# A change to a kernel

A Trainium2 kernel in raw Bass. Each change is traced through the code before it is run; then its result is given, and at the end why.

## The inputs

From the reference program:

~~~python
kernel_name = 'mk_perceiver_d1_seqx_r8_8704a6'
~~~

The reference program's inputs, by name, type and shape:

~~~text
x: float32 [1, 64, 256]
ctx_2048: float32 [1, 6272, 256]
L0_xattn_Wq: float32 [256, 256]
L0_xattn_Wk: float32 [256, 256]
L0_xattn_Wv: float32 [256, 256]
L0_attn_wq_codes: float32 [256, 2048]
L0_attn_wq_scales: float32 [8, 2048]
L0_attn_bq: float32 [2048]
L0_attn_wk_codes: float32 [256, 2048]
L0_attn_wk_scales: float32 [8, 2048]
L0_attn_bk: float32 [2048]
L0_attn_wv_codes: float32 [256, 2048]
L0_attn_wv_scales: float32 [8, 2048]
L0_attn_bv: float32 [2048]
L0_attn_wo_codes: float32 [2048, 256]
L0_attn_wo_scales: float32 [64, 256]
L0_attn_bo: float32 [256]
L0_ffn_gate_w: float32 [8, 256]
L0_ffn_gate_bias: float32 [8]
L0_ffn_shared_gw: float32 [704, 256]
L0_ffn_shared_dw: float32 [256, 352]
L0_ffn_up_w: float32 [8, 352, 256]
L0_ffn_down_w: float32 [8, 256, 176]
~~~

## The kernel

This version passes the check below. Parts that the changes do not touch are left out, as marked.

~~~python
from contextlib import ExitStack
import concourse.bass as bass
from concourse import mybir
F32 = mybir.dt.float32
F32R = mybir.dt.float32r
F16 = mybir.dt.float16
U32 = mybir.dt.uint32
ACT = mybir.ActivationFunctionType
ALU = mybir.AluOpType
AX_X = mybir.AxisListType.X
P = 128
N = 64
D = 256
DC = D // P
M = 6272
T = M // P
XH, XD = 32, 8
PAIRS = XH // 2
TERMS = 3
ROWS = TERMS * XD
RT = P // 2
PR = 2 * ROWS
KC = PAIRS * RT // P
VW = 2 * XD + 1
CT = 32
CG = P // CT
HALF = N * XH // 2
SH, SD = 16, 128
HJ = SH // 2
HB = HJ // 2
FEAT = SH * SD
QB = 32
WS = 1024
RING = 2
NSL = DC * FEAT // WS
NB = D // QB
NQKV = 3 * NSL
UNITS = 4 * NSL
E, TOPK, H, HS = 8, 2, 176, 352
HC = H // 2
NR = E // 2 + 1
U = 8
PROJ, KV, TR, PV = 5, 4, 3, -1
FIRST, LAST = -(PROJ + 1), T - PV
HEAD = KV
LOOP0 = 1 - PV
ITERS = (T - PROJ - 1 - LOOP0) // U
LOOP1 = LOOP0 + ITERS * U
LAG = 7
DEQ0, DEQ = 3, 3
LN_EPS, RMS_EPS = 1e-5, 1e-6
class Tile:
    def __init__(self, i, c):
        self.i, self.c = i, c
    def ahead(self, k):
        return Tile(self.i, self.c + k)
    def exists(self):
        return self.i is not None or 0 <= self.c < T
    def slot(self, n):
        return self.c % n
    def count(self, per=1, plus=0):
        at = per * self.c + plus
        if self.i is None:
            return at if at > 0 else None
        return self.i * (U * per) + at
    def landed(self):
        n = (self.c // 4 + 1) * 16
        return n if self.i is None else self.i * (16 * U // 4) + n
def steps(engine, body, after):
    for c in range(FIRST, LOOP0):
        body(Tile(None, c))
        if c in after:
            after[c]()
    with engine.Fori(0, ITERS) as i:
        for j in range(U):
            body(Tile(i, LOOP0 + j))
    for c in range(LOOP1, LAST + 1):
        body(Tile(None, c))
def wait(engine, semaphore, count):
    if count is not None:
        engine.wait_ge(semaphore, count)
def perceiver(nc, x, ctx_t, xwq, xwkv, codes, scales, wo_scales, qkv_bias, bo, gate_w, gate_bias,
              up_w, down_w, eye, expert_ids, pair_heads, out):
    with ExitStack() as stack:
        def sb(name, shape, dt=F32):
            return stack.enter_context(nc.sbuf_tensor(name, shape, dt))
        def sem(name):
            return stack.enter_context(nc.semaphore(name))
        once = {}
        def ready(name):
            if name not in once:
                once[name] = sem(name)
            return once[name]
# ... lines 94 to 97 left out
        eps_rms = sb("eps_rms", [P, 1])
# ... lines 99 to 101 left out
        wkv_hi = sb("wkv_hi", [P, DC, 2 * D], F32R)
        wkv_lo = sb("wkv_lo", [P, DC, 2 * D], F32R)
        w_all = sb("w_all", [P, 4 * NSL, WS])
        s_ring = sb("s_ring", [P, RING, WS])
        bias_t = sb("bias_t", [SD, 3, SH])
        bo_sb = sb("bo_sb", [N, D])
        gate_sb = sb("gate_sb", [P, DC, E])
        gb_sb = sb("gb_sb", [P, E])
        up_sb = sb("up_sb", [P, DC, NR, 2, 2 * H])
        dn_sb = sb("dn_sb", [HC, NR, 2, 2, D])
        ctx_f = sb("ctx_f", [P, 4, DC, P])
        ctx_hi = sb("ctx_hi", [P, 2, DC, P], F32R)
        ctx_lo = sb("ctx_lo", [P, 2, DC, P], F32R)
        k_sq = sb("k_sq", [P, 2, D])
        k_ss = sb("k_ss", [P, 2, XH])
        k_ln = sb("k_ln", [P, 2, XH])
        k_r = sb("k_r", [P, 2, XH])
        k_n = sb("k_n", [P, 2, D])
        k12 = sb("k12", [P, 4, PAIRS, RT], F16)
        v_flat = sb("v_flat", [P, 8 * PAIRS * VW])
        v_sb = v_flat[:].rearrange("p (s r v) -> p s r v", s=8, r=PAIRS)
        kT = sb("kT", [P, 4, KC, P], F16)
        q_blk = sb("q_blk", [P, KC, 2, N], F16)
        blk_mask = sb("blk_mask", [P, 2])
        zeros = sb("zeros", [P, 512], F16)
        room = sb("room", [P, 4 * HALF])
        probs = room[:, 0:4 * HALF].rearrange("p (s h n) -> p s h n", s=2, h=2)
# ... lines 129 to 162 left out
        g_sum = sb("g_sum", [P, 2])
        g_we = sb("g_we", [P, E // 2])
        sig, act_g, hid = (room[:, k * NR * H:(k + 1) * NR * H].rearrange("p (r n) -> p r n", n=H) for k in range(3))
        heT = room[0:HC, 3 * NR * H:3 * NR * H + 2 * NR * P].rearrange("p (r s m) -> p r s m", r=NR, s=2)
        ps = stack.enter_context(nc.psum_tensor("ps", [P, 8, 512], F32))
        ps_scores = [ps[:, 0:2, :], ps[:, 2:4, :]]
        ps_kv = [ps[:, 4, :], ps[:, 5, :]]
        ps_o = ps[:, 6, :]
        ps_oT = ps[0:N, 0:2, :].rearrange("p s (r v) -> p s r v", v=CT)
        ps_qk = [[ps[:, 0, :], ps[:, 2, :]], [ps[:, 1, :], ps[:, 3, :]]]
        ps_qkT = [[ps[:, 6, :], ps[:, 0, :]], [ps[:, 7, :], ps[:, 1, :]]]
        ps_v = [ps[:, 4, :], ps[:, 5, :]]
        ps_s = [ps[:, 2 + s, 0:2 * P] for s in range(2)]
        ps_pT = [ps[:, 6 + s, 0:2 * P] for s in range(2)]
        ps_oTh = [[ps[:, 2 * s + b, 0:HB * N].rearrange("p (j n) -> p j n", n=N) for b in range(2)] for s in range(2)]
        ps_wo, ps_down = ps[:, 7, 0:D], ps[:, 6, 0:D]
        ctx_in = [sem(f"ctx_in{k}") for k in range(4)]
        ctx_hi_done, ctx_lo_done = sem("ctx_hi_done"), sem("ctx_lo_done")
        kv_mm, sq_done, ss_done = sem("kv_mm"), sem("sq_done"), sem("ss_done")
        ln_done, r_done, kn_done = sem("ln_done"), sem("r_done"), sem("kn_done")
        k1_done, k2_done, v_done = sem("k1_done"), sem("k2_done"), sem("v_done")
        keys_in = [sem(f"keys_in{k}") for k in range(4)]
        scores_mm, exp_done, pv_done = sem("scores_mm"), sem("exp_done"), sem("pv_done")
        codes_in = [sem(f"codes_in{k}") for k in range(RING)]
        scales_in = [sem(f"scales_in{k}") for k in range(RING)]
# ... lines 188 to 196 left out
        def key_parts(tile):
            return k12[:, tile.slot(4), :, 0:PR].rearrange("p r (h a d) -> p r h a d", h=2, a=TERMS)
        def key_part(tile, a):
            return key_parts(tile)[:, :, :, a, :]
        block = stack.enter_context(nc.Block())
        @block.sync
        def _(sp):
            sp.dma_start(x_sb[:], x).then_inc(ready("x_in"), 16)
            sp.dma_start(wkv_f[:, 1], xwkv[:, 1]).then_inc(ready("wkv_in1"), 16)
            def load(t):
                if t >= 4:
                    sp.wait_ge(ctx_hi_done, t - 3)
                    sp.wait_ge(ctx_lo_done, t - 3)
                sp.dma_start(ctx_f[:, t % 4], ctx_t[t]).then_inc(ctx_in[t % 4], 16)
            def turn(t):
                sp.wait_ge(k2_done, t + 1)
                if t >= 4:
                    sp.wait_ge(scores_mm, 2 * t - 6)
                rows = k12[:, t % 4].rearrange("p r w -> p (r w)")
                sp.dma_start_transpose(kT[:, t % 4], rows).then_inc(keys_in[t % 4], 16)
            def load_codes(u):
                sp.dma_start(w_all[:, u], codes[:, u]).then_inc(codes_in[u % RING], 16)
            def load_scales(u):
                sp.wait_ge(ring_free[u % RING], u // RING + 1)
                if u < NQKV:
                    sp.dma_start(s_ring[:, u % RING, 0:512], scales[u].unsqueeze(0).to_broadcast(
                        [P // NB, NB, 512])).then_inc(scales_in[u % RING], 16)
                else:
                    sp.dma_start(s_ring[:, u % RING], wo_scales[u - NQKV].unsqueeze(0).to_broadcast(
                        [QB, P // QB, WS])).then_inc(scales_in[u % RING], 16)
            def load_round(r):
                sp.dma_start(up_sb[:, :, r], up_w[:, :, r]).then_inc(ready("up_in"), 16)
                sp.dma_start(dn_sb[:, r], down_w[:, r]).then_inc(ready("down_in"), 16)
            small = ((bias_t[:], qkv_bias), (bo_sb[:], bo.to_broadcast([N, D])), (gate_sb[:], gate_w),
                     (gb_sb[:], gate_bias.to_broadcast([P, E])), (iota[:], expert_ids))
            sp.dma_start(wq_sb[:], xwq).then_inc(ready("wq_in"), 16)
            load(1)
            sp.dma_start(blk_mask[:], pair_heads).then_inc(ready("mask_in"), 16)
            for t in range(2, T + LAG):
                if t >= LAG:
# ... lines 237 to 243 left out
                    load_scales(u)
                if 2 <= t < 2 + len(small):
                    dst, src = small[t - 2]
                    sp.dma_start(dst, src).then_inc(ready("small_in"), 16)
            for r in range(NR):
                load_round(r)
            sp.wait_ge(ready("y"), 1)
            sp.dma_start(out, x_sb[:]).then_inc(ready("out_written"), 16)
            sp.wait_ge(ready("out_written"), 16)
        @block.gpsimd
        def _(pool):
            pool.memset(zeros[:], 0.0).then_inc(ready("zeros"), 1)
            pool.memset(q_room[:, :, PR:RT], 0.0).then_inc(ready("pads"), 1)
            pool.memset(k12[:, :, :, PR:RT], 0.0).then_inc(ready("pads"), 1)
            pool.memset(v_sb[:, :, :, VW - 1], 1.0).then_inc(ready("v_ones"), 1)
            for k in range(RING):
                pool.memset(s_ring[0:1, k, 0:1], 0.0).then_inc(ring_free[k], 1)
            pool.wait_ge(ready("eye_in"), 16)
            nc.gpsimd.tensor_copy(ident16[:], ident[:]).then_inc(ready("ident16"), 1)
            def dequantise(u):
                pool.wait_ge(codes_in[u % RING], (u // RING + 1) * 16)
                pool.wait_ge(scales_in[u % RING], (u // RING + 1) * 16)
                if u < NQKV:
                    w = w_all[:, u].rearrange("p (c n) -> p c n", c=DC)
                    s = s_ring[:, u % RING, 0:512].unsqueeze(1).to_broadcast([P, DC, 512])
                else:
                    w, s = w_all[:, u], s_ring[:, u % RING]
                nc.gpsimd.tensor_tensor(w, w, s, ALU.mult).then_inc(ring_free[u % RING], 1)
            for c in range(FIRST, LAST + 1):
                t = Tile(None, c)
                split, keys = t.ahead(PROJ + 1), t.ahead(TR)
                if split.exists():
                    wait(pool, ctx_hi_done, split.count(plus=1))
                    nc.gpsimd.tensor_tensor(ctx_lo[:, split.slot(2)], ctx_f[:, split.slot(4)],
                                            ctx_hi[:, split.slot(2)].bitcast(F32),
                                            ALU.subtract).then_inc(ctx_lo_done, 1)
                if keys.exists():
                    wait(pool, k1_done, keys.count(plus=1))
                    nc.gpsimd.tensor_tensor(
                        key_part(keys, 2),
                        k_n[:, keys.slot(2)].rearrange("p (r h d) -> p r h d", h=2, d=XD),
                        key_part(keys, 0), ALU.subtract).then_inc(k2_done, 1)
                u, piece = divmod(c - DEQ0, DEQ)
                if 0 <= u < UNITS and piece == 0:
                    dequantise(u)
        def layernorm_act(act, name):
            act.wait_ge(ready(name + "_stats"), 2)
            nc.scalar.activation(rs[:, 0:1], mv[:, 1:2], ACT.Ln, bias=eps_ln[0:N]).then_inc(ready(name + "_ln"), 1)
            act.wait_ge(ready(name + "_ln"), 1)
            nc.scalar.activation(rs[:, 1:2], rs[:, 0:1], ACT.Exp, scale=-0.5).then_inc(ready(name + "_r"), 1)
        @block.scalar
        def _(act):
            nc.scalar.preload_act_table_set("natural_log_exp_and_others")
            act.dma_start(wkv_f[:, 0], xwkv[:, 0]).then_inc(ready("wkv_in0"), 16)
            act.dma_start(ident[:], eye).then_inc(ready("eye_in"), 16)
            act.dma_start(ctx_f[:, 0], ctx_t[0]).then_inc(ctx_in[0], 16)
            act.wait_ge(ready("eps_set"), 2)
            layernorm_act(act, "ln1")
            def rounded_weights(c):
                act.wait_ge(ready(f"wkv_in{c}"), 16)
                nc.scalar.activation(wkv_hi[:, c], wkv_f[:, c], ACT.Copy).then_inc(ready(f"wkv_hi{c}"), 1)
            rounded_weights(0)
            act.wait_ge(ctx_in[0], 16)
            nc.scalar.activation(ctx_hi[:, 0], ctx_f[:, 0], ACT.Copy).then_inc(ctx_hi_done, 1)
            rounded_weights(1)
            def queries_copied():
                act.wait_ge(ready("q_mm"), 1)
                nc.scalar.activation(q_f[:], ps[0:N, 0, 0:D], ACT.Copy).then_inc(ready("q_copied"), 1)
                act.wait_ge(ready("q_copied"), 1)
                nc.scalar.activation(q_sq[:], q_f[:], ACT.Square).then_inc(ready("q_sq"), 1)
            def queries_rms():
                act.wait_ge(ready("q_ss"), 1)
                nc.scalar.activation(q_ss[:, 1], q_ss[:, 0], ACT.Ln, bias=eps_rms[0:N],
                                     scale=1.0 / XD).then_inc(ready("q_ln"), 1)
                act.wait_ge(ready("q_ln"), 1)
                nc.scalar.activation(q_ss[:, 2], q_ss[:, 1], ACT.Exp, scale=-0.5).then_inc(ready("q_r"), 1)
            def exps(t, half):
                wait(act, scores_mm, t.count(2, half + 1))
                wait(act, pv_done, t.count(2, half - 3))
                nc.scalar.activation(probs[:, t.slot(2), half], ps_scores[half].rearrange("p b n -> p (b n)"),
                                     ACT.Exp).then_inc(exp_done, 1)
            def step(t):
                if t.exists():
                    exps(t, 0)
                r = t.ahead(KV)
                if r.exists():
                    a = r.slot(2)
                    wait(act, kv_mm, r.count(plus=1))
                    wait(act, ss_done, r.count(plus=-1))
                    nc.scalar.activation(k_sq[:, a], ps_kv[a][:, 0:D], ACT.Square).then_inc(sq_done, 1)
                if r.i is None and 0 <= r.c < HEAD:
                    nc.scalar.activation(v_sb[:, r.slot(8), :, 0:2 * XD], ps_kv[r.slot(2)][:, D:2 * D].rearrange("p (r v) -> p r v", v=2 * XD),
                                         ACT.Copy).then_inc(v_done, 1)
                if t.exists():
                    exps(t, 1)
                if r.exists():
                    wait(act, ss_done, r.count(plus=1))
                    nc.scalar.activation(k_ln[:, a], k_ss[:, a], ACT.Ln, bias=eps_rms[:],
                                         scale=1.0 / XD).then_inc(ln_done, 1)
                    wait(act, ln_done, r.count(plus=1))
                    wait(act, kn_done, r.count(plus=-1))
                    nc.scalar.activation(k_r[:, a], k_ln[:, a], ACT.Exp, scale=-0.5).then_inc(r_done, 1)
            steps(act, step, {-4: queries_copied, -3: queries_rms})
            layernorm_act(act, "ln2")
            for s in range(2):
                act.wait_ge(qk_mm, 2 * s + 1)
                nc.scalar.activation(qk_sb[:, 0, s], ps_qk[0][s], ACT.Copy).then_inc(q_out, 1)
                act.wait_ge(qk_mm, 2 * s + 2)
                nc.scalar.activation(qk_sb[:, 1, s], ps_qk[1][s], ACT.Copy).then_inc(k_out, 1)
            for s in range(2):
                pairs = slice(2 * s, 2 * s + 2)
                act.wait_ge(att_shifted, s + 1)
                nc.scalar.activation(s_p[:, pairs], s_p[:, pairs], ACT.Exp, scale=float(SD) ** -0.5).then_inc(att_exp, 1)
                act.wait_ge(v_mm, s + 1)
                nc.scalar.activation(v_tok[:, s * 512:(s + 1) * 512], ps_v[s], ACT.Copy).then_inc(v_out, 1)
                act.wait_ge(pT_mm, s + 1)
                nc.scalar.activation(pT[:, pairs], ps_pT[s].rearrange("p (i m) -> p i m", m=P),
                                     ACT.Copy).then_inc(pT_out, 1)
            layernorm_act(act, "ln3")
            act.wait_ge(ready("gate_mm"), 1)
            nc.scalar.activation(g_sc[:], ps[:, 6, 0:E], ACT.Sigmoid).then_inc(ready("gate_scores"), 1)
            def hidden_out(r):
                act.wait_ge(hT_mm, r + 1)
                nc.scalar.activation(heT[:, r], ps[0:HC, r, 0:2 * P].rearrange("p (s m) -> p s m", s=2),
                                     ACT.Copy).then_inc(hT_out, 1)
            for r in range(NR):
                act.wait_ge(up_mm, r + 1)
                nc.scalar.activation(sig[:, r], ps[:, r, 0:H], ACT.Sigmoid).then_inc(sig_done, 1)
                if r >= 2:
                    hidden_out(r - 2)
# ... lines 374 to 396 left out
        def _(dve):
# ... lines 398 to 401 left out
            for c in range(DC):
                dve.wait_ge(ready(f"wkv_hi{c}"), 1)
                nc.vector.tensor_tensor(wkv_lo[:, c], wkv_f[:, c], wkv_hi[:, c].bitcast(F32), ALU.subtract).then_inc(
                    ready(f"wkv_lo{c}"), 1)
            dve.wait_ge(ready("ln1_hT_mm"), 1)
            nc.vector.tensor_copy(hT[:], ps[:, 5, 0:DC * N].rearrange("p (c n) -> p c n", c=DC)).then_inc(
                ready("ln1_hT"), 1)
            qn = q_n[:].rearrange("p (h d) -> p h d", d=XD)
            qp = q_n[:].rearrange("p (r h d) -> p r h d", h=2, d=XD)
            def queries_squared():
                dve.wait_ge(ready("q_sq"), 1)
                nc.vector.tensor_reduce(q_ss[:, 0], q_sq[:].rearrange("p (h d) -> p h d", d=XD), AX_X,
                                        ALU.add).then_inc(ready("q_ss"), 1)
            def queries_split():
                dve.wait_ge(ready("q_r"), 1)
                nc.vector.scalar_tensor_tensor(
                    qn, q_f[:].rearrange("p (h d) -> p h d", d=XD), float(XD) ** -0.5,
                    q_ss[:, 2].unsqueeze(2).to_broadcast([N, XH, XD]), ALU.mult, ALU.mult).then_inc(
                    ready("q_n"), 1)
                dve.wait_ge(ready("q_n"), 1)
                for a in (0, 2):
                    nc.vector.tensor_copy(q_parts[:, :, :, a, :], qp).then_inc(ready("q_parts"), 1)
                dve.wait_ge(ready("q_parts"), 2)
                nc.vector.tensor_tensor(q_parts[:, :, :, 1, :], qp, q_parts[:, :, :, 0, :],
                                        ALU.subtract).then_inc(ready("q_parts"), 1)
            def queries_placed():
                dve.wait_ge(ready("qT_mm"), 1)
                dve.wait_ge(ready("mask_in"), 16)
                q_t = ps[:, 1, :].bitcast(F16)[:, 0:KC * N].rearrange("p (c n) -> p c n", c=KC)
                for s in range(2):
                    nc.vector.tensor_scalar(q_blk[:, :, s], q_t, blk_mask[:, s:s + 1], None,
                                            ALU.mult).then_inc(ready("q_blk"), 1)
            def split_context(t):
                split = t.ahead(PROJ + 1)
                if split.i is None and split.c == 0:
                    return
                if split.exists():
                    a = split.slot(4)
                    n = (split.c // 4 + 1) * 16
                    dve.wait_ge(ctx_in[a], n if split.i is None else split.i * (16 * U // 4) + n)
                    if split.i is None and split.c == 1:
                        dve.wait_ge(ctx_hi_done, 1)
                    wait(dve, kv_mm, split.count(plus=-1))
                    nc.vector.tensor_copy(ctx_hi[:, split.slot(2)], ctx_f[:, a]).then_inc(ctx_hi_done, 1)
            def keys_summed(r):
                wait(dve, sq_done, r.count(plus=1))
                wait(dve, ln_done, r.count(plus=-1))
                nc.vector.tensor_reduce(k_ss[:, r.slot(2)], k_sq[:, r.slot(2)].rearrange(
                    "p (h d) -> p h d", d=XD), AX_X, ALU.add).then_inc(ss_done, 1)
            def values_copied(r):
                wait(dve, kv_mm, r.count(plus=1))
                wait(dve, pv_done, r.count(2, -10))
                if r.i is None and r.c == HEAD:
                    dve.wait_ge(v_done, HEAD)
                nc.vector.tensor_copy(
                    v_sb[:, r.slot(8), :, 0:2 * XD],
                    ps_kv[r.slot(2)][:, D:2 * D].rearrange("p (r v) -> p r v", v=2 * XD)).then_inc(v_done, 1)
            def keys_scaled(r):
                kn = k_n[:, r.slot(2)].rearrange("p (h d) -> p h d", d=XD)
                wait(dve, r_done, r.count(plus=1))
                wait(dve, k2_done, r.count(plus=-1))
                nc.vector.tensor_tensor(
                    kn, ps_kv[r.slot(2)][:, 0:D].rearrange("p (h d) -> p h d", d=XD),
                    k_r[:, r.slot(2)].unsqueeze(2).to_broadcast([P, XH, XD]), ALU.mult).then_inc(kn_done, 1)
                wait(dve, kn_done, r.count(plus=1))
                back = r.ahead(-4)
                if back.exists():
                    dve.wait_ge(keys_in[back.slot(4)], back.landed())
                pairs = k_n[:, r.slot(2)].rearrange("p (r h d) -> p r h d", h=2, d=XD)
                nc.vector.tensor_copy(key_parts(r)[:, :, :, 0:2, :], pairs.unsqueeze(3).to_broadcast(
                    [P, PAIRS, 2, 2, XD])).then_inc(k1_done, 1)
            def step(t):
                r = t.ahead(KV)
                if r.i is None and r.c < HEAD:
                    if r.exists():
                        keys_summed(r)
                    split_context(t)
                    if r.exists():
                        keys_scaled(r)
                else:
                    split_context(t)
                    if r.exists():
                        keys_summed(r)
                        values_copied(r)
                        keys_scaled(r)
            steps(dve, step, {-4: queries_squared, -3: queries_split, -2: queries_placed})
            dve.wait_ge(pv_done, 2 * T)
            nc.vector.tensor_copy(o_sb[:], ps_o).then_inc(ready("o_sb"), 1)
            dve.wait_ge(ready("oT_cross"), 1)
            nc.vector.reciprocal(o_den[:], ps_oT[:, :, :, VW - 1]).then_inc(ready("o_den"), 1)
            dve.wait_ge(ready("o_den"), 1)
            for h in range(2):
                nc.vector.tensor_tensor(
                    o_cat[:, :, h, :], ps_oT[:, h, :, h * XD:(h + 1) * XD],
                    o_den[:, h].unsqueeze(2).to_broadcast([N, PAIRS, XD]), ALU.mult).then_inc(ready("o_cat"), 1)
            dve.wait_ge(ready("o_cat"), 2)
            nc.vector.tensor_tensor(x1[:], x_sb[:], o_cat[:].rearrange("p r h d -> p (r h d)"), ALU.add).then_inc(
# ... lines 499 to 503 left out
            dve.wait_ge(ready("ln2_hT_mm"), 1)
            nc.vector.tensor_copy(hT[:], ps[:, 5, 0:DC * N].rearrange("p (c n) -> p c n", c=DC)).then_inc(
                ready("ln2_hT"), 1)
            def turned(w, s, turned_mm):
                dve.wait_ge(turned_mm, s + 1)
                heads = slice(s * HB, (s + 1) * HB)
                nc.vector.tensor_tensor(
                    qkT[:, w, heads], ps_qkT[w][s].rearrange("p (j b n) -> p j b n", j=HB, b=2),
                    bias_t[:, w].rearrange("p (b j) -> p j b", b=2)[:, heads].unsqueeze(3).to_broadcast([SD, HB, 2, N]),
                    ALU.add).then_inc(biased, 1)
            def shifted(s):
                sc = ps_s[s].rearrange("p (i b k) -> p i b k", i=2, b=2)
                pairs = slice(2 * s, 2 * s + 2)
                dve.wait_ge(att_mm, s + 1)
                nc.vector.tensor_reduce(s_max[:, pairs], sc, AX_X, ALU.max).then_inc(att_max, 1)
                dve.wait_ge(att_max, s + 1)
                nc.vector.tensor_tensor(s_p[:, pairs], sc, s_max[:, pairs].unsqueeze(3).to_broadcast([P, 2, 2, N]),
                                        ALU.subtract).then_inc(att_shifted, 1)
            def normalised(s):
                pairs = slice(2 * s, 2 * s + 2)
                dve.wait_ge(att_exp, s + 1)
                nc.vector.tensor_reduce(s_sum[:, pairs], s_p[:, pairs], AX_X, ALU.add).then_inc(att_sum, 1)
                dve.wait_ge(att_sum, s + 1)
                nc.vector.reciprocal(s_inv[:, pairs], s_sum[:, pairs]).then_inc(att_inv, 1)
                dve.wait_ge(att_inv, s + 1)
                nc.vector.tensor_tensor(s_p[:, pairs], s_p[:, pairs], s_inv[:, pairs].unsqueeze(3).to_broadcast(
                    [P, 2, 2, N]), ALU.mult).then_inc(att_p, 1)
            def values_out(s):
                heads = slice(s * HB, (s + 1) * HB)
                dve.wait_ge(oT_mm, s + 1)
                for b in range(2):
                    nc.vector.tensor_tensor(
                        oT[:, b, heads], ps_oTh[s][b],
                        bias_t[:, 2, b * HJ + s * HB:b * HJ + (s + 1) * HB].unsqueeze(2).to_broadcast([SD, HB, N]),
                        ALU.add).then_inc(oT_out, 1)
# ... lines 539 to 560 left out
            def link(i):
                route[0] += 1
                i.then_inc(r, 1)
                dve.wait_ge(r, route[0])
# ... lines 565 to 593 left out
        def _(pe):
            def transpose_h(name):
                pe.wait_ge(ready(name + "_h"), 1)
                for c in range(DC):
                    last = nc.tensor.transpose(ps[:, 5, c * N:(c + 1) * N], h_sb[:, c * P:(c + 1) * P],
                                               ident[0:N, 0:N])
                last.then_inc(ready(name + "_hT_mm"), 1)
            def keep_busy(n):
                for _ in range(n):
                    nc.tensor.matmul(ps[:, 3, :], zeros[:, 0:P], zeros[:], start=True, stop=True, skip_group_check=True)
            def contract(dst, rhs, **flags):
                for c in range(DC):
                    last = nc.tensor.matmul(dst, hT[:, c, :], rhs(c), start=(c == 0), stop=(c == DC - 1))
                return last
# ... lines 608 to 612 left out
            def queries_mm():
                pe.wait_ge(ready("wq_in"), 16)
                pe.wait_ge(ready("ln1_hT"), 1)
                contract(ps[0:N, 0, 0:D], lambda c: wq_sb[:, c, :]).then_inc(ready("q_mm"), 1)
            def queries_turned():
# ... lines 618 to 624 left out
                last.then_inc(ready("qT_mm"), 1)
            def scores(t, half):
                if half == 0:
                    if t.i is None and t.c == 0:
                        pe.wait_ge(ready("q_blk"), 2)
                        pe.wait_ge(ready("v_ones"), 1)
                    pe.wait_ge(keys_in[t.slot(4)], t.landed())
                wait(pe, exp_done, t.count(2, half - 1))
                for k in range(PAIRS // 2):
                    r = half * PAIRS // 2 + k
                    e, at = k % 2, k // 2 * P
                    rows = slice(e * RT, e * RT + PR)
                    last = nc.tensor.matmul(ps_scores[half][:, e, at:at + P], kT[rows, t.slot(4), r // 2],
                                            q_blk[rows, r // 2].rearrange("p h n -> p (h n)"), start=(k < 2),
                                            stop=(k >= PAIRS // 2 - 2), skip_group_check=True)
                last.then_inc(scores_mm, 1)
            def values(t, half):
                wait(pe, exp_done, t.count(2, half + 1))
                if half == 0:
                    wait(pe, v_done, t.count(plus=1))
                for k in range(PAIRS // 2):
                    r = half * PAIRS // 2 + k
                    j, g = r % CG, r // CG
                    at = k % 2 * 512 + k // 2 * P
                    last = nc.tensor.matmul(ps_o[CT * j:CT * j + VW, g * P:(g + 1) * P], v_sb[:, t.slot(8), r],
                                            probs[:, t.slot(2), half, at:at + P], start=False,
                                            stop=False, skip_group_check=True)
                last.then_inc(pv_done, 1)
            def step(t):
                pv, kv = t.ahead(PV), t.ahead(PROJ)
                for half in range(2):
                    if t.exists():
                        scores(t, half)
                for half in range(2):
                    if pv.exists():
                        values(pv, half)
                if kv.exists():
                    wait(pe, ctx_hi_done, kv.count(plus=1))
                    wait(pe, v_done, kv.count(plus=-1))
                    wait(pe, kn_done, kv.count(plus=-1))
                    a = kv.slot(2)
                    for c in range(DC):
                        if kv.i is None and kv.c == 0:
                            pe.wait_ge(ready(f"wkv_hi{c}"), 1)
                        nc.tensor.matmul(ps_kv[a], ctx_hi[:, a, c], wkv_hi[:, c], start=(c == 0), stop=False)
                        if kv.i is None and kv.c == 0:
                            pe.wait_ge(ready(f"wkv_lo{c}"), 1)
                        nc.tensor.matmul(ps_kv[a], ctx_hi[:, a, c], wkv_lo[:, c], start=False, stop=False)
                    wait(pe, ctx_lo_done, kv.count(plus=1))
                    for c in range(DC):
                        last = nc.tensor.matmul(ps_kv[a], ctx_lo[:, a, c], wkv_hi[:, c], start=False, stop=(c == DC - 1))
                    last.then_inc(kv_mm, 1)
            steps(pe, step, {-5: queries_mm, -2: queries_turned})
            pe.wait_ge(ready("o_sb"), 1)
            for h in range(2):
                for g in range(CG):
                    at = g * P + h * N
                    last = nc.tensor.transpose(ps[0:N, h, g * P:(g + 1) * P], o_sb[:, at:at + N], ident[:])
            last.then_inc(ready("oT_cross"), 1)
# ... lines 684 to 688 left out
            def project(dst, w, s):
                for c in range(DC):
                    for b in range(2):
                        last = nc.tensor.matmul(dst[b * N:(b + 1) * N], hT[:, c, :],
                                                w_all[:, 3 * (2 * b + s) + w, c * 512:(c + 1) * 512],
                                                start=(c == 0), stop=(c == DC - 1), skip_group_check=True)
                return last
            def turn_heads(w, s, copied, done):
                pe.wait_ge(copied, s + 1)
                for j in range(HB):
                    last = nc.tensor.transpose(ps_qkT[w][s][:, j * P:(j + 1) * P],
                                               qk_sb[:, w, s, j * SD:(j + 1) * SD], ident[:])
                last.then_inc(done, 1)
# ... lines 702 to 710 left out
            def turn_probs(s):
                pe.wait_ge(att_p, s + 1)
                for i in range(2):
                    last = nc.tensor.transpose(ps_pT[s][:, i * P:(i + 1) * P],
                                               s_p[:, 2 * s + i].rearrange("p b k -> p (b k)"), ident[:])
                last.then_inc(pT_mm, 1)
# ... lines 717 to 727 left out
            def join_heads(s):
                pe.wait_ge(oT_out, 2 * s + 2)
                for j in range(s * HB, (s + 1) * HB):
                    for b in range(2):
                        last = nc.tensor.matmul(ps_wo[b * N:(b + 1) * N], oT[:, b, j], wo[:, b * HJ + j],
                                                start=(j == 0), stop=(j == HJ - 1), skip_group_check=True)
                return last
# ... lines 735 to 763 left out
            def go_up(r):
                for c in range(DC):
                    for a in range(2):
                        last = nc.tensor.matmul(ps[a * N:(a + 1) * N, r, 0:2 * H], hT[:, c, :], up_sb[:, c, r, a],
                                                start=(c == 0), stop=(c == DC - 1), skip_group_check=True)
                last.then_inc(up_mm, 1)
            def turn_hidden(r):
                pe.wait_ge(hid_done, r + 1)
                for s in range(2):
                    last = nc.tensor.transpose(ps[0:HC, r, s * P:(s + 1) * P], hid[:, r, s * HC:(s + 1) * HC], ident[:])
                last.then_inc(hT_mm, 1)
            def go_down(r):
                pe.wait_ge(hT_out, r + 1)
                for s in range(2):
                    for a in range(2):
                        last = nc.tensor.matmul(ps_down[a * N:(a + 1) * N], heT[:, r, s, a * N:(a + 1) * N],
                                                dn_sb[:, r, a, s], start=(r == 0 and s == 0),
                                                stop=(r == NR - 1 and s == 1), skip_group_check=True)
                return last
# ... lines 783 to 795 left out
def kernel(x, ctx_2048, L0_xattn_Wq, L0_xattn_Wk, L0_xattn_Wv, L0_attn_wq_codes, L0_attn_wq_scales,
# ... lines 797 to 803 left out
    def rows(w):
        w = np.asarray(w)
        return w.reshape(NB, DC, P // NB, w.shape[1]).transpose(2, 0, 1, 3).reshape(P, DC, w.shape[1])
    wkv = np.concatenate([np.asarray(L0_xattn_Wk), np.asarray(L0_xattn_Wv)])
    wkv = wkv.reshape(XH, XD, 2, D).transpose(2, 0, 1, 3).reshape(2 * D, D)
    def v_cols(w):
        w = np.asarray(w)
        return w.reshape(-1, SH, P // QB, QB).transpose(0, 1, 3, 2).reshape(w.shape)
# ... lines 812 to 826 left out
    arrays = {
# ... lines 828 to 843 left out
        "expert_ids": np.tile(np.arange(E, dtype=np.float32), (P, 1)),
# ... lines 845 to 848 left out
    args = [nc.dram_tensor(n, a.shape, mybir.dt.from_np(a.dtype), kind="ExternalInput").ap()
            for n, a in arrays.items()]
    out = nc.dram_tensor("out", (N, D), F32, kind="ExternalOutput").ap()
# ... lines 852 to 855 left out
~~~

## The check

Each version is built for the chip and then run in the instruction-level simulator with its race detector on. The run must end, and the outputs must be finite and agree with the reference within bounds. A version can fail by a data race, a semaphore race, a deadlock, NaN or inf, wrong values, a read of memory that it has not written, or a refusal by the build. The simulator fills memory that was never written with NaN and refuses most reads of bytes that still belong to an earlier tile.

## Change 1, to the kernel above

~~~diff
--- before.py
+++ after.py
@@ -39,15 +39,16 @@
 E, TOPK, H, HS = 8, 2, 176, 352
 HC = H // 2
 NR = E // 2 + 1
-U = 8
-PROJ, KV, TR, PV = 5, 4, 3, -1
-FIRST, LAST = -(PROJ + 1), T - PV
-HEAD = KV
-LOOP0 = 1 - PV
-ITERS = (T - PROJ - 1 - LOOP0) // U
+U = 12
+SPLIT, PROJ, KV, TR = 9, 7, 6, 4
+FIRST, LAST = -SPLIT, T
+HEAD = 6
+LOOP0 = 4
+ITERS = (T - SPLIT - LOOP0) // U
 LOOP1 = LOOP0 + ITERS * U
-LAG = 7
-DEQ0, DEQ = 3, 3
+LAG = 9
+DEQ0, DEQ = 2, 3
+BANKS, VALUES = 3, 12
 LN_EPS, RMS_EPS = 1e-5, 1e-6
 class Tile:
     def __init__(self, i, c):
@@ -58,6 +59,17 @@
         return self.i is not None or 0 <= self.c < T
     def slot(self, n):
         return self.c % n
+    def is_odd(self):
+        return self.c % 2 == 1
+    def is_first(self, n):
+        return self.i is None and self.c < n
+    def batch(self, plus=0):
+        if self.i is None and self.c < 2:
+            return self.c + 1 + plus if self.c + 1 + plus > 0 else None
+        at = self.c // 2 + 2 + plus
+        if self.i is None:
+            return at if at > 0 else None
+        return self.i * (U // 2) + at
     def count(self, per=1, plus=0):
         at = per * self.c + plus
         if self.i is None:
@@ -108,18 +120,18 @@
         gate_sb = sb("gate_sb", [P, DC, E])
         gb_sb = sb("gb_sb", [P, E])
         up_sb = sb("up_sb", [P, DC, NR, 2, 2 * H])
-        dn_sb = sb("dn_sb", [HC, NR, 2, 2, D])
         ctx_f = sb("ctx_f", [P, 4, DC, P])
-        ctx_hi = sb("ctx_hi", [P, 2, DC, P], F32R)
-        ctx_lo = sb("ctx_lo", [P, 2, DC, P], F32R)
+        ctx_hi = sb("ctx_hi", [P, 4, DC, P], F32R)
+        ctx_lo = sb("ctx_lo", [P, 4, DC, P], F32R)
         k_sq = sb("k_sq", [P, 2, D])
-        k_ss = sb("k_ss", [P, 2, XH])
-        k_ln = sb("k_ln", [P, 2, XH])
-        k_r = sb("k_r", [P, 2, XH])
-        k_n = sb("k_n", [P, 2, D])
+        k_ss = sb("k_ss", [P, 2, 2, XH])
+        k_ln = sb("k_ln", [P, 2, 2, XH])
+        k_r = sb("k_r", [P, 2, 2, XH])
+        k_n = sb("k_n", [P, 4, D])
         k12 = sb("k12", [P, 4, PAIRS, RT], F16)
-        v_flat = sb("v_flat", [P, 8 * PAIRS * VW])
-        v_sb = v_flat[:].rearrange("p (s r v) -> p s r v", s=8, r=PAIRS)
+        late = sb("late", [P, NR * 4 * D])
+        dn_sb = late[0:HC, :].rearrange("p (r a s d) -> p r a s d", r=NR, a=2, s=2)
+        v_sb = late[:, 0:VALUES * PAIRS * VW].rearrange("p (s r v) -> p s r v", s=VALUES, r=PAIRS)
         kT = sb("kT", [P, 4, KC, P], F16)
         q_blk = sb("q_blk", [P, KC, 2, N], F16)
         blk_mask = sb("blk_mask", [P, 2])
@@ -166,7 +178,7 @@
         heT = room[0:HC, 3 * NR * H:3 * NR * H + 2 * NR * P].rearrange("p (r s m) -> p r s m", r=NR, s=2)
         ps = stack.enter_context(nc.psum_tensor("ps", [P, 8, 512], F32))
         ps_scores = [ps[:, 0:2, :], ps[:, 2:4, :]]
-        ps_kv = [ps[:, 4, :], ps[:, 5, :]]
+        ps_kv = [ps[:, 4, :], ps[:, 5, :], ps[:, 7, :]]
         ps_o = ps[:, 6, :]
         ps_oT = ps[0:N, 0:2, :].rearrange("p s (r v) -> p s r v", v=CT)
         ps_qk = [[ps[:, 0, :], ps[:, 2, :]], [ps[:, 1, :], ps[:, 3, :]]]
@@ -178,6 +190,7 @@
         ps_wo, ps_down = ps[:, 7, 0:D], ps[:, 6, 0:D]
         ctx_in = [sem(f"ctx_in{k}") for k in range(4)]
         ctx_hi_done, ctx_lo_done = sem("ctx_hi_done"), sem("ctx_lo_done")
+        half_mm = sem("half_mm")
         kv_mm, sq_done, ss_done = sem("kv_mm"), sem("sq_done"), sem("ss_done")
         ln_done, r_done, kn_done = sem("ln_done"), sem("r_done"), sem("kn_done")
         k1_done, k2_done, v_done = sem("k1_done"), sem("k2_done"), sem("v_done")
@@ -226,6 +239,7 @@
                         [QB, P // QB, WS])).then_inc(scales_in[u % RING], 16)
             def load_round(r):
                 sp.dma_start(up_sb[:, :, r], up_w[:, :, r]).then_inc(ready("up_in"), 16)
+            def load_down(r):
                 sp.dma_start(dn_sb[:, r], down_w[:, r]).then_inc(ready("down_in"), 16)
             small = ((bias_t[:], qkv_bias), (bo_sb[:], bo.to_broadcast([N, D])), (gate_sb[:], gate_w),
                      (gb_sb[:], gate_bias.to_broadcast([P, E])), (iota[:], expert_ids))
@@ -247,6 +261,9 @@
                     sp.dma_start(dst, src).then_inc(ready("small_in"), 16)
             for r in range(NR):
                 load_round(r)
+            sp.wait_ge(pv_done, 2 * T)
+            for r in range(NR):
+                load_down(r)
             sp.wait_ge(ready("y"), 1)
             sp.dma_start(out, x_sb[:]).then_inc(ready("out_written"), 16)
             sp.wait_ge(ready("out_written"), 16)
@@ -271,17 +288,17 @@
                 nc.gpsimd.tensor_tensor(w, w, s, ALU.mult).then_inc(ring_free[u % RING], 1)
             for c in range(FIRST, LAST + 1):
                 t = Tile(None, c)
-                split, keys = t.ahead(PROJ + 1), t.ahead(TR)
+                split, keys = t.ahead(SPLIT), t.ahead(TR)
                 if split.exists():
                     wait(pool, ctx_hi_done, split.count(plus=1))
-                    nc.gpsimd.tensor_tensor(ctx_lo[:, split.slot(2)], ctx_f[:, split.slot(4)],
-                                            ctx_hi[:, split.slot(2)].bitcast(F32),
+                    nc.gpsimd.tensor_tensor(ctx_lo[:, split.slot(4)], ctx_f[:, split.slot(4)],
+                                            ctx_hi[:, split.slot(4)].bitcast(F32),
                                             ALU.subtract).then_inc(ctx_lo_done, 1)
                 if keys.exists():
                     wait(pool, k1_done, keys.count(plus=1))
                     nc.gpsimd.tensor_tensor(
                         key_part(keys, 2),
-                        k_n[:, keys.slot(2)].rearrange("p (r h d) -> p r h d", h=2, d=XD),
+                        k_n[:, keys.slot(4)].rearrange("p (r h d) -> p r h d", h=2, d=XD),
                         key_part(keys, 0), ALU.subtract).then_inc(k2_done, 1)
                 u, piece = divmod(c - DEQ0, DEQ)
                 if 0 <= u < UNITS and piece == 0:
@@ -322,28 +339,43 @@
                 wait(act, pv_done, t.count(2, half - 3))
                 nc.scalar.activation(probs[:, t.slot(2), half], ps_scores[half].rearrange("p b n -> p (b n)"),
                                      ACT.Exp).then_inc(exp_done, 1)
+            def squares(r):
+                wait(act, kv_mm, r.count(plus=1))
+                wait(act, ss_done, r.count(plus=-1))
+                nc.scalar.activation(k_sq[:, r.slot(2)], ps_kv[r.slot(BANKS)][:, 0:D], ACT.Square).then_inc(sq_done, 1)
+            def values_first(r):
+                nc.scalar.activation(
+                    v_sb[:, r.slot(VALUES), :, 0:2 * XD],
+                    ps_kv[r.slot(BANKS)][:, D:2 * D].rearrange("p (r v) -> p r v", v=2 * XD),
+                    ACT.Copy).then_inc(v_done, 1)
+            def keys_rms(r, first, last):
+                a = r.slot(4) // 2
+                wait(act, ss_done, r.count(plus=1))
+                nc.scalar.activation(k_ln[:, a, first:last + 1], k_ss[:, a, first:last + 1], ACT.Ln, bias=eps_rms[:],
+                                     scale=1.0 / XD).then_inc(ln_done, 1)
+                wait(act, ln_done, r.batch())
+                wait(act, kn_done, r.count(plus=-3 - last))
+                nc.scalar.activation(k_r[:, a, first:last + 1], k_ln[:, a, first:last + 1], ACT.Exp,
+                                     scale=-0.5).then_inc(r_done, 1)
             def step(t):
+                r = t.ahead(KV)
                 if t.exists():
                     exps(t, 0)
-                r = t.ahead(KV)
-                if r.exists():
-                    a = r.slot(2)
-                    wait(act, kv_mm, r.count(plus=1))
-                    wait(act, ss_done, r.count(plus=-1))
-                    nc.scalar.activation(k_sq[:, a], ps_kv[a][:, 0:D], ACT.Square).then_inc(sq_done, 1)
-                if r.i is None and 0 <= r.c < HEAD:
-                    nc.scalar.activation(v_sb[:, r.slot(8), :, 0:2 * XD], ps_kv[r.slot(2)][:, D:2 * D].rearrange("p (r v) -> p r v", v=2 * XD),
-                                         ACT.Copy).then_inc(v_done, 1)
-                if t.exists():
+                if t.exists() and not t.is_odd():
                     exps(t, 1)
                 if r.exists():
-                    wait(act, ss_done, r.count(plus=1))
-                    nc.scalar.activation(k_ln[:, a], k_ss[:, a], ACT.Ln, bias=eps_rms[:],
-                                         scale=1.0 / XD).then_inc(ln_done, 1)
-                    wait(act, ln_done, r.count(plus=1))
-                    wait(act, kn_done, r.count(plus=-1))
-                    nc.scalar.activation(k_r[:, a], k_ln[:, a], ACT.Exp, scale=-0.5).then_inc(r_done, 1)
-            steps(act, step, {-4: queries_copied, -3: queries_rms})
+                    squares(r)
+                    if r.is_first(HEAD):
+                        values_first(r)
+                if t.exists() and t.is_odd():
+                    exps(t, 1)
+                if r.exists() and r.is_first(2):
+                    keys_rms(r, r.c, r.c)
+                elif r.exists() and r.is_odd():
+                    keys_rms(r, 0, 1)
+                elif r.i is None and r.c == T - 1:
+                    keys_rms(r, 0, 0)
+            steps(act, step, {-6: queries_copied, -5: queries_rms})
             layernorm_act(act, "ln2")
             for s in range(2):
                 act.wait_ge(qk_mm, 2 * s + 1)
@@ -432,59 +464,63 @@
                     nc.vector.tensor_scalar(q_blk[:, :, s], q_t, blk_mask[:, s:s + 1], None,
                                             ALU.mult).then_inc(ready("q_blk"), 1)
             def split_context(t):
-                split = t.ahead(PROJ + 1)
+                split = t.ahead(SPLIT)
                 if split.i is None and split.c == 0:
                     return
                 if split.exists():
                     a = split.slot(4)
-                    n = (split.c // 4 + 1) * 16
-                    dve.wait_ge(ctx_in[a], n if split.i is None else split.i * (16 * U // 4) + n)
+                    dve.wait_ge(ctx_in[a], split.landed())
                     if split.i is None and split.c == 1:
                         dve.wait_ge(ctx_hi_done, 1)
-                    wait(dve, kv_mm, split.count(plus=-1))
-                    nc.vector.tensor_copy(ctx_hi[:, split.slot(2)], ctx_f[:, a]).then_inc(ctx_hi_done, 1)
+                    wait(dve, kv_mm, split.count(plus=-3))
+                    nc.vector.tensor_copy(ctx_hi[:, a], ctx_f[:, a]).then_inc(ctx_hi_done, 1)
             def keys_summed(r):
                 wait(dve, sq_done, r.count(plus=1))
-                wait(dve, ln_done, r.count(plus=-1))
-                nc.vector.tensor_reduce(k_ss[:, r.slot(2)], k_sq[:, r.slot(2)].rearrange(
+                wait(dve, ln_done, r.batch(-2))
+                nc.vector.tensor_reduce(k_ss[:, r.slot(4) // 2, r.slot(2)], k_sq[:, r.slot(2)].rearrange(
                     "p (h d) -> p h d", d=XD), AX_X, ALU.add).then_inc(ss_done, 1)
             def values_copied(r):
                 wait(dve, kv_mm, r.count(plus=1))
-                wait(dve, pv_done, r.count(2, -10))
+                wait(dve, pv_done, r.count(2, -16))
                 if r.i is None and r.c == HEAD:
                     dve.wait_ge(v_done, HEAD)
                 nc.vector.tensor_copy(
-                    v_sb[:, r.slot(8), :, 0:2 * XD],
-                    ps_kv[r.slot(2)][:, D:2 * D].rearrange("p (r v) -> p r v", v=2 * XD)).then_inc(v_done, 1)
+                    v_sb[:, r.slot(VALUES), :, 0:2 * XD],
+                    ps_kv[r.slot(BANKS)][:, D:2 * D].rearrange("p (r v) -> p r v", v=2 * XD)).then_inc(v_done, 1)
             def keys_scaled(r):
-                kn = k_n[:, r.slot(2)].rearrange("p (h d) -> p h d", d=XD)
-                wait(dve, r_done, r.count(plus=1))
-                wait(dve, k2_done, r.count(plus=-1))
+                kn = k_n[:, r.slot(4)].rearrange("p (h d) -> p h d", d=XD)
+                wait(dve, r_done, r.batch())
+                wait(dve, k2_done, r.count(plus=-3))
                 nc.vector.tensor_tensor(
-                    kn, ps_kv[r.slot(2)][:, 0:D].rearrange("p (h d) -> p h d", d=XD),
-                    k_r[:, r.slot(2)].unsqueeze(2).to_broadcast([P, XH, XD]), ALU.mult).then_inc(kn_done, 1)
+                    kn, ps_kv[r.slot(BANKS)][:, 0:D].rearrange("p (h d) -> p h d", d=XD),
+                    k_r[:, r.slot(4) // 2, r.slot(2)].unsqueeze(2).to_broadcast([P, XH, XD]),
+                    ALU.mult).then_inc(kn_done, 1)
+            def keys_rounded(r):
                 wait(dve, kn_done, r.count(plus=1))
                 back = r.ahead(-4)
                 if back.exists():
                     dve.wait_ge(keys_in[back.slot(4)], back.landed())
-                pairs = k_n[:, r.slot(2)].rearrange("p (r h d) -> p r h d", h=2, d=XD)
+                pairs = k_n[:, r.slot(4)].rearrange("p (r h d) -> p r h d", h=2, d=XD)
                 nc.vector.tensor_copy(key_parts(r)[:, :, :, 0:2, :], pairs.unsqueeze(3).to_broadcast(
                     [P, PAIRS, 2, 2, XD])).then_inc(k1_done, 1)
             def step(t):
                 r = t.ahead(KV)
-                if r.i is None and r.c < HEAD:
-                    if r.exists():
-                        keys_summed(r)
+                if r.exists() and r.is_first(HEAD):
+                    keys_summed(r)
                     split_context(t)
-                    if r.exists():
-                        keys_scaled(r)
                 else:
                     split_context(t)
                     if r.exists():
                         keys_summed(r)
                         values_copied(r)
-                        keys_scaled(r)
-            steps(dve, step, {-4: queries_squared, -3: queries_split, -2: queries_placed})
+                if r.exists() and (r.is_first(2) or (r.i is None and r.c == T - 1)):
+                    keys_scaled(r)
+                    keys_rounded(r)
+                elif r.exists() and r.is_odd():
+                    for k in (r.ahead(-1), r):
+                        keys_scaled(k)
+                        keys_rounded(k)
+            steps(dve, step, {-6: queries_squared, -5: queries_split, -4: queries_placed})
             dve.wait_ge(pv_done, 2 * T)
             nc.vector.tensor_copy(o_sb[:], ps_o).then_inc(ready("o_sb"), 1)
             dve.wait_ge(ready("oT_cross"), 1)
@@ -646,35 +682,63 @@
                     r = half * PAIRS // 2 + k
                     j, g = r % CG, r // CG
                     at = k % 2 * 512 + k // 2 * P
-                    last = nc.tensor.matmul(ps_o[CT * j:CT * j + VW, g * P:(g + 1) * P], v_sb[:, t.slot(8), r],
+                    last = nc.tensor.matmul(ps_o[CT * j:CT * j + VW, g * P:(g + 1) * P], v_sb[:, t.slot(VALUES), r],
                                             probs[:, t.slot(2), half, at:at + P], start=False,
                                             stop=False, skip_group_check=True)
                 last.then_inc(pv_done, 1)
+            def project_first(j):
+                for c in range(DC):
+                    pe.wait_ge(ctx_hi_done, 1)
+                    pe.wait_ge(ready(f"wkv_hi{c}"), 1)
+                    nc.tensor.matmul(ps_kv[0], ctx_hi[:, 0, c], wkv_hi[:, c], start=(c == 0), stop=False)
+                    pe.wait_ge(ready(f"wkv_lo{c}"), 1)
+                    nc.tensor.matmul(ps_kv[0], ctx_hi[:, 0, c], wkv_lo[:, c], start=False, stop=False)
+                pe.wait_ge(ctx_lo_done, 1)
+                for c in range(DC):
+                    last = nc.tensor.matmul(ps_kv[0], ctx_lo[:, 0, c], wkv_hi[:, c], start=False, stop=(c == DC - 1))
+                last.then_inc(kv_mm, 1)
+            top, low = slice(0, P // 2), slice(P // 2, P)
+            def project_halves(j):
+                upper, lower = j, j.ahead(-1)
+                if lower.i is None and lower.c == 0:
+                    lower = Tile(None, -1)
+                if upper.exists():
+                    wait(pe, ctx_hi_done, upper.count(plus=1))
+                    wait(pe, ctx_lo_done, upper.count(plus=1))
+                    wait(pe, v_done, upper.count(plus=1 - BANKS))
+                    wait(pe, kn_done, upper.count(plus=1 - BANKS))
+                terms = [(x, w, c) for x, w in ((ctx_hi, wkv_hi), (ctx_hi, wkv_lo), (ctx_lo, wkv_hi)) for c in range(DC)]
+                for k, (x, w, c) in enumerate(terms):
+                    if upper.exists():
+                        half = nc.tensor.matmul(ps_kv[upper.slot(BANKS)], x[top, upper.slot(4), c], w[top, c],
+                                                start=(k == 0), stop=False, skip_group_check=True)
+                        if k == len(terms) - 1:
+                            half.then_inc(half_mm, 1)
+                    if lower.exists():
+                        if k == 0:
+                            wait(pe, half_mm, lower.count())
+                        last = nc.tensor.matmul(ps_kv[lower.slot(BANKS)], x[low, lower.slot(4), c], w[low, c],
+                                                start=False, stop=(k == len(terms) - 1), skip_group_check=True)
+                if lower.exists():
+                    last.then_inc(kv_mm, 1)
             def step(t):
-                pv, kv = t.ahead(PV), t.ahead(PROJ)
-                for half in range(2):
+                j, before = t.ahead(PROJ), t.ahead(-1)
+                if t.exists():
+                    scores(t, 0)
+                if t.exists() and not t.is_odd():
+                    scores(t, 1)
+                if j.i is None and j.c == 0:
+                    project_first(j)
+                elif j.exists() or j.ahead(-1).exists():
+                    project_halves(j)
+                if t.is_odd():
                     if t.exists():
-                        scores(t, half)
-                for half in range(2):
-                    if pv.exists():
-                        values(pv, half)
-                if kv.exists():
-                    wait(pe, ctx_hi_done, kv.count(plus=1))
-                    wait(pe, v_done, kv.count(plus=-1))
-                    wait(pe, kn_done, kv.count(plus=-1))
-                    a = kv.slot(2)
-                    for c in range(DC):
-                        if kv.i is None and kv.c == 0:
-                            pe.wait_ge(ready(f"wkv_hi{c}"), 1)
-                        nc.tensor.matmul(ps_kv[a], ctx_hi[:, a, c], wkv_hi[:, c], start=(c == 0), stop=False)
-                        if kv.i is None and kv.c == 0:
-                            pe.wait_ge(ready(f"wkv_lo{c}"), 1)
-                        nc.tensor.matmul(ps_kv[a], ctx_hi[:, a, c], wkv_lo[:, c], start=False, stop=False)
-                    wait(pe, ctx_lo_done, kv.count(plus=1))
-                    for c in range(DC):
-                        last = nc.tensor.matmul(ps_kv[a], ctx_lo[:, a, c], wkv_hi[:, c], start=False, stop=(c == DC - 1))
-                    last.then_inc(kv_mm, 1)
-            steps(pe, step, {-5: queries_mm, -2: queries_turned})
+                        scores(t, 1)
+                    for v in (before, t):
+                        for half in range(2):
+                            if v.exists():
+                                values(v, half)
+            steps(pe, step, {-7: queries_mm, -4: queries_turned})
             pe.wait_ge(ready("o_sb"), 1)
             for h in range(2):
                 for g in range(CG):
~~~

### Trace

1. Hunks, in order.
- Constants: `U` 12, `FIRST` -9, `LAST` 49, `LOOP0` 4, `ITERS` = 36//12 = 3, `LOOP1` 40, `LAG` 9, `DEQ0` 2.
- `Tile`: adds `is_odd`, `is_first`, `batch`.
- SBUF: `ctx_hi`, `ctx_lo` and `k_n` get 4 slots; `k_ss/k_ln/k_r` go in pairs; `dn_sb` and a 12-slot `v_sb` share `late`.
- `ps_kv` adds bank 7; new semaphore `half_mm`.
- SP: `load_down` goes behind `pv_done`.
- Pool: new offsets and slots.
- ACT: RMS per pair of tiles.
- DVE: scaling per pair, new counts.
- PE: projection in row halves; `values` on odd steps.

2. Loop arithmetic. The slot counts 2, 3, 4 and 12 all divide 12, and `landed` advances 48 per trip, three landings of 16 per slot. The loop runs t = 4..39, so the split tile peaks at 48 = T-1. Tile 48 reaches `r` at t = 42, outside the loop, so its special branches fire.

3. `batch`. Tiles 0, 1, (2,3), (4,5) give 1, 2, 3, 4; tile 48 gives 26. `keys_rms` runs for 0, 1, the 23 odd tiles 3..47 and 48: 26 increments of `ln_done` and of `r_done`. The counts agree.

4. `half_mm` and banks. Step -7 projects tile 0 whole. Step -6 runs upper 1 only (`half_mm` = 1). Step -5 runs upper 2 and lower 1 behind `wait(pe, half_mm, lower.count())` = 1. Step 20 runs upper 27 in bank 4 and lower 26 in bank 7. Step 42 runs lower 48 behind 48, reached after uppers 1..48. The Trainium skill (PSUM — Partial Sum Buffer) warns that two row tiles may not write one bank at once. Can they? Upper and lower of one step are in different banks, and lower j follows the completion of upper j through `half_mm`. Upper j reuses the bank of j-3 behind `kn_done` ≥ j-2, which lies after `kv_mm` of j-3. Only upper k = 0 has `start`, and no other printed matmul clears that bank before the lower half adds. The sum covers all 128 rows.

5. Operands. `x[top]`/`w[top]` start at partition 0, `x[low]`/`w[low]` both at 64, and the output is 512 fp32, one bank. The Trainium skill (TensorE: Matmul & The Clock Gate) allows tile rows at 0/32/64/96. It does not say whether float32r restricts row tiles, so this stays a risk.

6. Readers of `ps_kv`. DVE `values_copied(r)` follows `keys_summed(r)`, which waited `sq_done` r+1, so ACT's Square has left the bank. For r < 6 ACT's `values_first` precedes `keys_rms` in a FIFO queue, and `keys_scaled` waits `r_done`. The PE waits both `v_done` and `kn_done` at j-2. Bank 5 also holds the ln1 transpose: upper 1 at step -6 follows `queries_mm` (after -7), which waited `ln1_hT`. Later printed uses of bank 7 come after `o_sb`.

7. `k_r`: is `wait(act, kn_done, r.count(plus=-3 - last))` one short? At r = 5 the Exp overwrites `k_r[:, 0, 0:2]`, last read for tiles 0 and 1, which needs `kn_done` ≥ 2; the line asks 1. But ACT first waits `ss_done` ≥ 6, raised by `keys_summed(5)`. DVE issued that only after `keys_rounded(3)` passed `wait(dve, kn_done, 4)`. In the middle, r = 21 needs 18 and inherits 20. At r = 48 the line itself gives 45, tile 44. The order holds through `ss_done`. The same chain carries `r_done` and so guards `k_ln`.

8. Other rings.
- `k_ss`: r = 4 waits `ln_done` 2 (tiles 0, 1 read); r = 6 waits 3.
- `k_n`: tile k waits `k2_done` k-3, Pool's read of k-4, which itself followed `k1_done`.
- `ctx_hi`: `kv_mm` s-3 means lower s-4 is complete; Pool's `ctx_lo` write inherits that through `ctx_hi_done`.
- `k12`: still behind `keys_in` of k-4.
- `probs`: `pv_done` 2t+half-3 is exactly (t-2, half), and the increments keep tile order.
- `v_sb`: slot r-12 needs 2r-22; the wait is 2r-16, stricter.

9. `late`. It has 5120 elements; `v_sb` takes 12·16·17 = 3264. The ones column is memset over all 12 slots, and the PE waits `v_ones`. `load_down` waits `pv_done` 98, after the last read of `v_sb`, and those matmuls followed every `v_done`. SBUF grows by 4096 + 768 + 2048 bytes and drops `v_flat`, 8704 bytes: a net fall.

10. Deadlock, steady state. PE step t needs tile t+4 scaled. For even t DVE does that at step t-1 (r = t+5), needing `kv_mm` of tile t+5 from PE step t-1 and ACT step t-1, whose `exps(t-1, 1)` needs scores of PE step t-1. For odd t it was done at step t-2. On odd t the PE order is scores 0, projection, scores 1, values; ACT's is exp 0, Square, exp 1, which matches. `exps` on even t needs values of t-2, issued at PE step t-1. `values_copied` needs values of t-3, issued by step t-2. `keys_rounded` needs `turn(r-4)`, which needs scores of t-2. Every wait points to an earlier step.

11. Head and tail. ACT step -6 waits `ss_done` 1 from DVE step -6; `queries_squared` follows `queries_copied`, which needs `q_mm`. `queries_split` (after -5) needs `q_r`, behind ACT step -5 and `kv_mm` 2 from PE step -5. Upper 5 at step -2 needs tile 2 scaled at step -3, with lower 3 from PE step -3. `v_done` passes from ACT to DVE at `dve.wait_ge(v_done, HEAD)`. Tile 48's values run at step 49 as `before`, so `pv_done` ends at 98. `dequantise(15)` falls at c = 47, within `LAST`.

12. The SP lines 237 to 243 that place `turn`, `load` and `load_scales` are left out. `load_scales(u)` waits for `dequantise(u-2)` at Pool step 3u-4, which needs `load(3u+5)` and an earlier `turn`; whether the unseen placement respects that cannot be traced. The middle of `queries_turned` is also unseen.

13. Weighing. No printed line gives a certain fault. The short `kn_done` wait is closed by `wait(act, ss_done, r.count(plus=1))`. The riskiest new access is the lower-half matmul adding into a bank written by the other row tile, closed by `wait(pe, half_mm, lower.count())`. Remaining risks are a hang from the unseen SP placement and a refusal of 64-row float32r matmuls. The version is expected to pass.

Verdict before the run: it passes the check (chance of passing: 66 in 100).

### Result

The version passed the check. It also gave the right result on a Trainium2 chip.

## Why change 1 passed

A near version failed with a data race:

~~~text
PsumBankConflict: PSUM bank conflict (core 0): PE WRITE(ps) and the earlier PE WRITE(ps) both use PSUM bank 5, partitions 0-31, and nothing orders them: the earlier instruction is PE instruction #26 and engine PE is only synchronized with PE instructions through #12. PSUM collision: two Tensor Engine matmuls from different row tiles (stationary operands at SBUF partitions 0 and 64, tiling mode 64x128) write the same PSUM bank quadrant (partitions 0-127 and 0-127) without ordering. The PE array runs different row tiles of one tiling mode concurrently; on trn2 this is NRT error 1004 (PSUM_COLLISION) at 4 or more fp32 columns per matmul and silently wrong sums at 1-2 columns.
[cut]
~~~

From that version to this one:

~~~diff
--- before.py
+++ after.py
@@ -191,4 +191,5 @@
         ctx_in = [sem(f"ctx_in{k}") for k in range(4)]
         ctx_hi_done, ctx_lo_done = sem("ctx_hi_done"), sem("ctx_lo_done")
+        half_mm = sem("half_mm")
         kv_mm, sq_done, ss_done = sem("kv_mm"), sem("sq_done"), sem("ss_done")
         ln_done, r_done, kn_done = sem("ln_done"), sem("r_done"), sem("kn_done")
@@ -710,7 +711,11 @@
                 for k, (x, w, c) in enumerate(terms):
                     if upper.exists():
-                        nc.tensor.matmul(ps_kv[upper.slot(BANKS)], x[top, upper.slot(4), c], w[top, c],
-                                         start=(k == 0), stop=False, skip_group_check=True)
+                        half = nc.tensor.matmul(ps_kv[upper.slot(BANKS)], x[top, upper.slot(4), c], w[top, c],
+                                                start=(k == 0), stop=False, skip_group_check=True)
+                        if k == len(terms) - 1:
+                            half.then_inc(half_mm, 1)
                     if lower.exists():
+                        if k == 0:
+                            wait(pe, half_mm, lower.count())
                         last = nc.tensor.matmul(ps_kv[lower.slot(BANKS)], x[low, lower.slot(4), c], w[low, c],
                                                 start=False, stop=(k == len(terms) - 1), skip_group_check=True)
~~~

The easiest place to break was `project_halves`. Tile j's projection is summed in one PSUM bank by two row tiles: `x[top, ...]` from partition 0 in one step, `x[low, ...]` from partition 64 in the next.

The rule is in the message and in the Trainium skill (PSUM — Partial Sum Buffer): different row tiles may not write one bank at once, and software must order them. The same page says matmuls start and complete in program order. That does not stop row tiles from overlapping, so issue order is not enough.

The near version lacked both `half.then_inc(half_mm, 1)` and `wait(pe, half_mm, lower.count())`. Its message names bank 5 and stationary partitions 0 and 64. Bank 5 is `ps_kv[1]`, so the pair is likely tile 1's upper half (step -6) and lower half (step -5), with only the first matmul of upper 2 between them.

Here the sixth upper matmul of tile j raises `half_mm` to j, and the first lower matmul waits for j. The opposite direction, upper j after lower j-3, is held by `wait(pe, kn_done, upper.count(plus=1 - BANKS))`, which lies behind `kv_mm`. The projection before the change used full 128-row matmuls and needed no such wait. The near version on a chip: not run.

The trace in hindsight. Step 4 decided it: it named the row-tile hazard and closed it with `wait(pe, half_mm, lower.count())`. Its values recount correctly (1 at step -5, 48 at step 42).

Step 10's "Every wait points to an earlier step" is false. `squares(r)` waits `kv_mm` t+7 from the PE's same step t, and on odd t `values(t, half)` waits `exp_done` from the same step. The matching PE and ACT orders keep these free of cycles.

Steps 4, 6 and 12 rested partly on left-out lines (SP placement, `queries_turned`). The build and the chip run settle the doubt of step 5 about 64-row float32r matmuls. Both runs ended, which settles the hang doubt of step 12 for those runs.

To carry over. When a change splits a contraction into matmuls of one tiling mode whose operands start at different partition rows (here 0 and 64) but add into one PSUM bank quadrant, check that a wait or an explicit drain orders the first matmul of one row tile after the last matmul of the other. Check the same again where the bank is reused.
